# A change to a kernel

A Trainium2 kernel in Tile for eight cores. Each change is traced through the code before it is run; then its result is given, and at the end why.

## The inputs

From the reference program:

~~~python
kernel_name = 'mk_seq_postln_d1_jaxref_r8_f4312d'
~~~

The reference program's inputs, by name, type and shape, before any split over the cores:

~~~text
L0_attn_x: bfloat16 [8, 512, 128]
L0_attn_w_attn: bfloat16 [128, 384]
L0_attn_b_attn: bfloat16 [384]
L0_attn_w_proj: bfloat16 [128, 128]
L0_attn_b_proj: bfloat16 [128]
L0_ffn_router_w: bfloat16 [128, 8]
L0_ffn_expert_bias: bfloat16 [8]
L0_ffn_w1: bfloat16 [8, 128, 128]
L0_ffn_w2: bfloat16 [8, 128, 128]
L0_ffn_w3: bfloat16 [8, 128, 128]
L0_ffn_sw1: bfloat16 [128, 128]
L0_ffn_sw2: bfloat16 [128, 128]
L0_ffn_sw3: bfloat16 [128, 128]
~~~

## The kernel

This version passes the check below. Lines that stand in the diff are not repeated here, as marked.

~~~python
# ... lines 1 to 4 stand in the diff
BF = mybir.dt.bfloat16
AF = mybir.ActivationFunctionType
# ... lines 7 to 15 stand in the diff
    nc = tc.nc
    out = outs[0]
# ... lines 18 to 29 stand in the diff
        wa = cp.tile([128, 384], BF, name="wa")
        nc.scalar.dma_start(out=wa[:], in_=ins["L0_attn_w_attn"][:, :])
        S.preload_act_table_set("silu_and_others")
        ba = cp.tile([1, 384], BF, name="ba")
        nc.sync.dma_start(out=ba[:], in_=ins["L0_attn_b_attn"][:].unsqueeze(0))
        wpj = cp.tile([128, 128], BF, name="wpj")
        nc.sync.dma_start(out=wpj[:], in_=ins["L0_attn_w_proj"][:, :])
        bpj = cp.tile([1, 128], BF, name="bpj")
        nc.sync.dma_start(out=bpj[:], in_=ins["L0_attn_b_proj"][:].unsqueeze(0))
        rwb = cp.tile([128, 8], BF, name="rwb")
        nc.sync.dma_start(out=rwb[:], in_=ins["L0_ffn_router_w"][:, :])
        ebb = cp.tile([128, 8], BF, name="ebb")
        nc.sync.dma_start(out=ebb[:], in_=ins["L0_ffn_expert_bias"][:].unsqueeze(0).to_broadcast([128, 8]))
        w1 = cp.tile([128, 9, 128], BF, name="w1")
        w3 = cp.tile([128, 9, 128], BF, name="w3")
        w2 = cp.tile([128, 9, 128], BF, name="w2")
        for t, a, b in ((w1, "L0_ffn_w1", "L0_ffn_sw1"), (w3, "L0_ffn_w3", "L0_ffn_sw3"), (w2, "L0_ffn_w2", "L0_ffn_sw2")):
            nc.sync.dma_start(out=t[:, 0:8, :], in_=ins[a].rearrange("e d h -> d e h"))
            nc.sync.dma_start(out=t[:, 8, :], in_=ins[b][:, :])
        zer = cp.tile([128, 512], BF, name="zer")
        V.memset(zer[:].bitcast(U32), 0)
        ident = cp.tile([128, 128], BF, name="ident")
# ... lines 52 to 59 stand in the diff
        G.affine_select(out=sel[:], in_=sel[:], pattern=[[16, 8]], compare_op=ALU.is_ge, fill=0.0, base=9, channel_multiplier=-1)
        hm = cp.tile([128, 8], F32, name="hm")
        G.memset(hm[:], 1.0)
        G.affine_select(out=hm[:], in_=hm[:], pattern=[[-16, 8]], compare_op=ALU.is_ge, fill=0.0, base=0, channel_multiplier=1)
        G.affine_select(out=hm[:], in_=hm[:], pattern=[[16, 8]], compare_op=ALU.is_ge, fill=0.0, base=15, channel_multiplier=-1)
        ones = cp.tile([128, 128], BF, name="ones")
        G.memset(ones[:], 1.0)
        maskr = cp.tile([128, 128], BF, name="maskr")
        G.memset(maskr[:], 0.0)
        G.affine_select(out=maskr[:], in_=maskr[:], pattern=[[-1, 128]], compare_op=ALU.is_ge, fill=NEG, base=0, channel_multiplier=1)
        wqk = cp.tile([128, 2, 16, 16], BF, name="wqk")
        V.memset(wqk[:].bitcast(U32), 0)
        brow = cp.tile([128, 2, 16, 16], BF, name="brow")
        V.memset(brow[:].bitcast(U32), 0)
        V.memset(brow[0:1, 1, :, 8:10], -1.0)
        for i in (1, 0):
            V.tensor_copy(wqk[:, i, :, 0:8], wa[:, 128 * i : 128 * i + 128].rearrange("p (h d) -> p h d", d=8))
        for i in (1, 0):
            V.tensor_copy(brow[0:1, i, :, 0:8], ba[:, 128 * i : 128 * i + 128].rearrange("p (h d) -> p h d", d=8))
        ssum = cp.tile([128, 1], F32, name="ssum")
# ... lines 80 to 129 stand in the diff
        rec = cp.tile([128, 16, 8], F32, name="rec")
        for j in range(8):
            G.memset(rec[:, :, j : j + 1], 1.0 / (j + 1))
        tts = [None] * 4
        for i in (3, 2, 1, 0):
            t = cp.tile([128, 16, 16], BF, name=f"tt{i}")
            G.memset(t[:].bitcast(U32), 0)
            tts[i] = t
        va = cp.tile([128, 4, 16, 9], BF, name="va")
        G.memset(va[:], 1.0)
        identf = cp.tile([128, 128], F32, name="identf")
        G.tensor_copy(identf[:], ident[:])
        mhalf = cp.tile([128, 1], F32, name="mhalf")
        G.memset(mhalf[:], -0.5)
        rwf = cp.tile([128, 8], F32, name="rwf")
# ... lines 145 to 325 stand in the diff
~~~

## The check

Each version is built for the chip and then run in the instruction-level simulator with its race detector on. The run must end, and the outputs must be finite and agree with the reference within bounds. A version can fail by a data race, a semaphore race, a deadlock, NaN or inf, wrong values, a read of memory that it has not written, or a refusal by the build. The simulator fills memory that was never written with NaN and refuses most reads of bytes that still belong to an earlier tile. Tile gives a tile its slot at its first write; tiles of one tag take their slots in the order in which the code first writes them, while other ready work may be reordered; a deadlock over slots is found when the kernel is built. The race detector takes semaphore waits and drains, with what follows from them, as order. Queue order serves between TensorE's matmuls and transposes, except in the row-tile case below; on another engine it does not order a compute instruction's write after an earlier compute instruction's read, whatever the distance. It also counts as data races, when nothing orders them, two engines on one PSUM bank and 32-partition quadrant, reads included; two matmuls from different row tiles of one tiling mode into one bank and quadrant; and two Pool instructions in which different Q7 cores both read or both write the same 16 partitions, the cores being counted from each operand's start partition. A wait on an engine's compute instruction covers its earlier compute instructions. Most reads of SBUF or PSUM bytes last written under another tensor's name are refused, padding included.

## Change 1, to the kernel above

~~~diff
--- before.py
+++ after.py
@@ -1,4 +1,3 @@
-import itertools
 import math
 from concourse import mybir
 F32 = mybir.dt.float32
@@ -7,9 +6,94 @@
 ALU = mybir.AluOpType
 AX = mybir.AxisListType
 NEG = -1.0e30
-ORDER = [("r", 2), ("c", 3), ("r", 1), ("c", 2), ("f", 3), ("r", 0), ("c", 1), ("f", 2), ("c", 0), ("f", 1), ("f", 0)]
-FTAGS = {3: ["misc"], 2: ["misc"], 1: ["misc"], 0: ["z", "c"]}
-BUFS = {"z": 3, "c": 2, "misc": 2}
+SLACK = 60
+ORDER = (3, 2, 1, 0)
+BANKS = {"z": 3, "c": 2, "m": 2, "a": 1}
+def act(n, sb=False, ap=0):
+    return 51 + n / 1.2 + (42 if sb else 0) + 93 * ap
+def dve(n, rate=1, ap=0):
+    return 65 + n / (0.96 * rate) + 60 * ap
+def mm(n):
+    return n * 0.78
+class Bank:
+    def __init__(self, kinds):
+        self.kinds, self.left, self.tile, self.end = kinds, 0, None, 0.0
+    def __getitem__(self, k):
+        return self.tile[k]
+class Op:
+    def __init__(self, engs, fn, banks, wait):
+        self.engs, self.fn, self.banks, self.wait = engs, fn, banks, wait
+        self.deps, self.succ, self.level = [], [], 0.0
+class Plan:
+    SAME = {"V": 127, "S": 100, "G": 100, "T": 0, "D": 0}
+    HOP = 200
+    def __init__(self):
+        self.ops, self.writers = [], {}
+    def add(self, engs, fn, reads=(), writes=(), banks=(), wait=0):
+        op = Op(engs, fn, banks, wait)
+        for r in reads:
+            for w in self.writers.get(r, ()):
+                op.deps.append(w)
+                w.succ.append(op)
+        for w in writes:
+            self.writers.setdefault(w, []).append(op)
+        for b in banks:
+            b.left += 1
+        self.ops.append(op)
+        return op
+    def lag(self, src, dst):
+        return self.SAME[src] if src == dst else self.HOP
+    def run(self, tiles):
+        free = {k: [(0.0, t) for t in v] for k, v in tiles.items()}
+        for op in reversed(self.ops):
+            op.level = min(op.engs.values()) + op.wait + max([s.level + 150 for s in op.succ], default=0)
+        clock = dict.fromkeys("VSGTD", 0.0)
+        busy = dict.fromkeys("VSGTD", 0.0)
+        ready = [op for op in self.ops if not op.deps]
+        missing = {id(op): len(op.deps) for op in self.ops}
+        out = []
+        while ready:
+            cand = []
+            for op in ready:
+                slot = 0.0
+                for b in op.banks:
+                    if b.tile is None:
+                        slot = max(slot, min([f[0] for k in b.kinds for f in free[k]], default=math.inf))
+                if slot == math.inf:
+                    continue
+                best = None
+                for e, c in op.engs.items():
+                    t = max(clock[e], slot, max([d.end + d.wait + self.lag(d.eng, e) for d in op.deps], default=0))
+                    if best is None or t + c < best[0] + best[3]:
+                        best = (t, e, op, c)
+                cand.append(best)
+            if not cand:
+                raise RuntimeError("no instruction can be placed")
+            t0 = min(c[0] for c in cand)
+            eng = next(c[1] for c in cand if c[0] == t0)
+            t, e, op, c = max((c for c in cand if c[1] == eng and c[0] <= t0 + SLACK), key=lambda c: c[2].level)
+            ready.remove(op)
+            op.eng, op.start, op.end = e, t, t + c
+            clock[e] = op.end
+            busy[e] += c
+            for b in op.banks:
+                if b.tile is None:
+                    f = min((f[0], k, i) for k in b.kinds for i, f in enumerate(free[k]))
+                    b.kind = f[1]
+                    b.tile = free[f[1]].pop(f[2])[1]
+                b.left -= 1
+                b.end = max(b.end, op.end)
+                if not b.left:
+                    free[b.kind].append((b.end + self.HOP, b.tile))
+            op.tiles = [b.tile for b in op.banks]
+            out.append(op)
+            for s in op.succ:
+                missing[id(s)] -= 1
+                if not missing[id(s)]:
+                    ready.append(s)
+        assert len(out) == len(self.ops)
+        self.end, self.busy = max(op.end + op.wait for op in out), busy
+        return out
 def input_shard_spec():
     return {"L0_attn_x": (("core_a", "core_b", "hbm"), None, None)}
 def kernel(tc, ins, outs):
@@ -18,12 +102,9 @@
     V, S, G, T = nc.vector, nc.scalar, nc.gpsimd, nc.tensor
     with (
         tc.sbuf_pool(name="const", bufs=1) as cp,
-        tc.sbuf_pool(name="work", bufs=2) as wp,
-        tc.sbuf_pool(name="big", bufs=2) as bp,
         tc.psum_pool(name="ps", bufs=1) as pp,
     ):
-        def misc(n=512):
-            return pp.tile([128, n], F32, name="misc", tag="misc", bufs=2)
+        banks = {k: [pp.tile([128, 512], F32, name=f"{k}{i}") for i in range(n)] for k, n in BANKS.items()}
         U32 = mybir.dt.uint32
         xt = cp.tile([128, 4, 128], BF, name="xt")
         nc.sync.dma_start(out=xt[:], in_=ins["L0_attn_x"][0].rearrange("(t p) c -> p t c", p=128))
@@ -52,8 +133,7 @@
         G.memset(ident[:], 1.0)
         G.affine_select(out=ident[:], in_=ident[:], pattern=[[-1, 128]], compare_op=ALU.is_equal, fill=0.0, base=0, channel_multiplier=1)
         for i in range(5):
-            wm = misc()
-            T.matmul(wm[:], zer[:, 0:128], zer[:], start=True, stop=True)
+            T.matmul(banks["m"][i % 2][:], zer[:, 0:128], zer[:], start=True, stop=True)
         sel = cp.tile([128, 8], F32, name="sel")
         G.memset(sel[:], 1.0)
         G.affine_select(out=sel[:], in_=sel[:], pattern=[[-16, 8]], compare_op=ALU.is_ge, fill=0.0, base=-8, channel_multiplier=1)
@@ -80,50 +160,6 @@
         V.tensor_reduce(out=ssum[:], in_=sel[:], axis=AX.X, op=ALU.add)
         sc = cp.tile([128, 1], F32, name="sc")
         V.tensor_scalar(sc[:], ssum[:], 1.0 - 1.0 / math.sqrt(8.0), 1.0 / math.sqrt(8.0), op0=ALU.mult, op1=ALU.add)
-        xTp = misc()
-        for t in range(4):
-            T.matmul(xTp[:, 128 * t : 128 * t + 128], xt[:, t, :], ident[:], start=True, stop=True)
-        xT = cp.tile([128, 512], BF, name="xT")
-        V.tensor_copy(xT[:, 0:256], xTp[:, 0:256])
-        S.copy(xT[:, 256:512], xTp[:, 256:512])
-        def wcol(i, pk):
-            return wqk[:, i, 8 * pk : 8 * pk + 8, :].rearrange("p h r -> p (h r)")
-        def bcol(i, pk):
-            return brow[:, i, 8 * pk : 8 * pk + 8, :].rearrange("p h r -> p (h r)")
-        def qproj(qt, tt):
-            tag = "z" if tt is None else "c"
-            qp = pp.tile([128, 512], F32, name=tag, tag=tag, bufs=BUFS[tag])[:, 0:256]
-            for pk in range(2):
-                o = qp[:, 128 * pk : 128 * pk + 128]
-                T.matmul(o, wcol(0, pk), xT[:, 128 * qt : 128 * qt + 128], start=True, stop=False)
-                T.matmul(o, bcol(0, pk), ones[:], start=False, stop=tt is None)
-                if tt is not None:
-                    T.matmul(o, tt[:, 8 * pk : 8 * pk + 8, :].rearrange("p h r -> p (h r)"), ident[:], start=False, stop=True)
-            q = wp.tile([128, 2, 128], BF, name="qa", tag="qa", bufs=3)
-            S.activation(q[:].rearrange("p k q -> p (k q)"), qp, AF.Copy, scale=sc[:])
-            return q
-        kbp = pp.tile([128, 512], F32, name="c", tag="c", bufs=2)
-        for pk in range(2):
-            T.matmul(kbp[:, pk : pk + 1], bcol(1, pk), ones[:, 0:1], start=True, stop=True)
-        kb_ = cp.tile([128, 2], F32, name="kb_")
-        V.tensor_copy(kb_[:], kbp[:, 0:2])
-        kT = cp.tile([128, 2, 512], BF, name="kT")
-        kpad = cp.tile([128, 16, 512], BF, name="kpad")
-        def kpads(hs):
-            for h in hs:
-                if h < 3:
-                    V.tensor_scalar(kpad[:, h, :], kT[:, h // 8, :], hm[:, h % 8 : h % 8 + 1], None, op0=ALU.mult)
-                else:
-                    S.activation(kpad[:, h, :], kT[:, h // 8, :], AF.Copy, scale=hm[:, h % 8 : h % 8 + 1])
-        kp0 = pp.tile([128, 512], F32, name="c", tag="c", bufs=2)
-        T.matmul(kp0[:], wcol(1, 0), xT[:], start=True, stop=True)
-        V.tensor_scalar(kT[:, 0, :], kp0[:], kb_[:, 0:1], None, op0=ALU.add)
-        q3 = qproj(3, None)
-        kpads(range(0, 5))
-        kp1 = misc()
-        T.matmul(kp1[:], wcol(1, 1), xT[:], start=True, stop=True)
-        S.activation(kT[:, 1, :], kp1[:], AF.Identity, bias=kb_[:, 1:2])
-        kpads(range(5, 16))
         segm = cp.tile([128, 16, 8], F32, name="segm")
         G.memset(segm[:], 1.0)
         G.memset(segm[:, :, 0:1], 0.0)
@@ -145,181 +181,243 @@
         G.tensor_scalar(rwf[:], rwb[:], 0.5, 0.0, op0=ALU.mult, op1=ALU.add)
         ebf = cp.tile([128, 8], F32, name="ebf")
         G.tensor_copy(ebf[:], ebb[:])
-        tau_t = {}
+        P = Plan()
+        ZC, C_, Z_ = ("z", "c"), ("c",), ("z",)
+        def tile(shape, dt, name):
+            return cp.tile(shape, dt, name="t_" + name)
+        def copy(e, dst, src):
+            S.copy(dst, src) if e == "S" else V.tensor_copy(dst, src)
+        xT = tile([128, 512], BF, "xT")
+        b = Bank(("m",))
+        def f(e, b=b):
+            for t in range(4):
+                T.matmul(b[:, 128 * t : 128 * t + 128], xt[:, t, :], ident[:], start=True, stop=True)
+        P.add({"T": mm(512)}, f, (), ("xTp",), (b,))
+        P.add({"V": dve(256)}, lambda e, b=b: V.tensor_copy(xT[:, 0:256], b[:, 0:256]), ("xTp",), ("xT",), (b,))
+        P.add({"S": act(256)}, lambda e, b=b: S.copy(xT[:, 256:512], b[:, 256:512]), ("xTp",), ("xT",), (b,))
+        def wcol(i, pk):
+            return wqk[:, i, 8 * pk : 8 * pk + 8, :].rearrange("p h r -> p (h r)")
+        def bcol(i, pk):
+            return brow[:, i, 8 * pk : 8 * pk + 8, :].rearrange("p h r -> p (h r)")
+        def qproj(qt, tt):
+            key = ("q", qt, tt is not None)
+            q = tile([128, 2, 128], BF, f"q{qt}{int(tt is not None)}")
+            b = Bank(Z_ if tt is None else C_)
+            def f(e):
+                for pk in range(2):
+                    o = b[:, 128 * pk : 128 * pk + 128]
+                    T.matmul(o, wcol(0, pk), xT[:, 128 * qt : 128 * qt + 128], start=True, stop=False)
+                    T.matmul(o, bcol(0, pk), ones[:], start=False, stop=tt is None)
+                    if tt is not None:
+                        T.matmul(o, tt[:, 8 * pk : 8 * pk + 8, :].rearrange("p h r -> p (h r)"), ident[:], start=False, stop=True)
+            P.add({"T": mm(512 if tt is None else 768)}, f, ("xT",) if tt is None else ("xT", ("tt", qt)), (key + ("p",),), (b,))
+            P.add({"S": act(256, ap=1)}, lambda e: S.activation(q[:].rearrange("p k q -> p (k q)"), b[:, 0:256], AF.Copy, scale=sc[:]), (key + ("p",),), (key,), (b,))
+            return q, key
+        kb_ = tile([128, 2], F32, "kb_")
+        kT = tile([128, 2, 512], BF, "kT")
+        kpad = tile([128, 16, 512], BF, "kpad")
+        b = Bank(C_)
+        def f(e, b=b):
+            for pk in range(2):
+                T.matmul(b[:, pk : pk + 1], bcol(1, pk), ones[:, 0:1], start=True, stop=True)
+        P.add({"T": 60}, f, (), ("kbp",), (b,))
+        P.add({"V": 70}, lambda e, b=b: V.tensor_copy(kb_[:], b[:, 0:2]), ("kbp",), ("kb",), (b,))
+        for pk in range(2):
+            b = Bank(("m", "c"))
+            P.add({"T": mm(512)}, lambda e, b=b, pk=pk: T.matmul(b[:], wcol(1, pk), xT[:], start=True, stop=True), ("xT",), (("kp", pk),), (b,))
+            def f(e, b=b, pk=pk):
+                if e == "V":
+                    V.tensor_scalar(kT[:, pk, :], b[:], kb_[:, pk : pk + 1], None, op0=ALU.add)
+                else:
+                    S.activation(kT[:, pk, :], b[:], AF.Identity, bias=kb_[:, pk : pk + 1])
+            P.add({"V": dve(512, ap=1), "S": act(512, ap=1)}, f, (("kp", pk), "kb"), (("kT", pk),), (b,))
+        for h in range(16):
+            def f(e, h=h):
+                m = hm[:, h % 8 : h % 8 + 1]
+                if e == "V":
+                    V.tensor_scalar(kpad[:, h, :], kT[:, h // 8, :], m, None, op0=ALU.mult)
+                else:
+                    S.activation(kpad[:, h, :], kT[:, h // 8, :], AF.Copy, scale=m)
+            P.add({"V": dve(512, 4, 1)} if h < 3 else {"S": act(512, True, 1)}, f, (("kT", h // 8),), (("kpad", h),))
         def rpass(qt):
             n = 128 * (qt + 1)
-            q = q3 if qt == 3 else qproj(qt, None)
-            m8 = wp.tile([128, 16, 8], F32, name="m8", tag="m8", bufs=3)
+            q, qk = qproj(qt, None)
+            m8 = tile([128, 16, 8], F32, f"m8{qt}")
             for h in range(16):
-                z = pp.tile([128, 512], F32, name="z", tag="z", bufs=3)
-                T.matmul(z[:, 0:n], q[:, h // 8, :], kpad[:, h, 0:n], start=True, stop=False)
-                T.matmul(z[:, n - 128 : n], ident[:], maskr[:], start=False, stop=True)
-                V.max(out=m8[:, h, :], in_=z[:, 0:n])
-            cs = wp.tile([128, 16, 8], F32, name="cs", tag="cs", bufs=3)
+                b = Bank(Z_)
+                def f(e, h=h, b=b):
+                    T.matmul(b[:, 0:n], q[:, h // 8, :], kpad[:, h, 0:n], start=True, stop=False)
+                    T.matmul(b[:, n - 128 : n], ident[:], maskr[:], start=False, stop=True)
+                P.add({"T": mm(n + 128)}, f, (qk, ("kpad", h)), (("z", qt, h),), (b,))
+                P.add({"V": dve(n)}, lambda e, h=h, b=b: V.max(out=m8[:, h, :], in_=b[:, 0:n]), (("z", qt, h),), (("m8", qt),), (b,))
+            cs = tile([128, 16, 8], F32, f"cs{qt}")
+            cd = tile([128, 16, 8], F32, f"cd{qt}")
+            tau = tile([128, 16], F32, f"tau{qt}")
+            tt = tts[qt]
             fl = lambda t: t[:].rearrange("p h k -> p (h k)")
-            V.tensor_tensor_scan(out=fl(cs), data0=fl(segm), data1=fl(m8), initial=0.0, op0=ALU.mult, op1=ALU.add)
-            cd = wp.tile([128, 16, 8], F32, name="cd", tag="cd", bufs=3)
-            V.scalar_tensor_tensor(out=fl(cd), in0=fl(cs), scalar=-1.0, in1=fl(rec), op0=ALU.add, op1=ALU.mult)
-            tau = wp.tile([128, 16], F32, name="tau", tag="tau", bufs=3)
-            V.tensor_reduce(out=tau[:], in_=cd[:], axis=AX.X, op=ALU.max)
-            tt = tts[qt]
-            V.tensor_copy(tt[:, :, 8], tau[:])
-            V.tensor_tensor(out=tt[:, :, 9], in0=tau[:], in1=tt[:, :, 8], op=ALU.subtract)
-        y_t = {}
+            P.add({"V": 316}, lambda e: V.tensor_tensor_scan(out=fl(cs), data0=fl(segm), data1=fl(m8), initial=0.0, op0=ALU.mult, op1=ALU.add), (("m8", qt),), (("cs", qt),))
+            P.add({"V": 202}, lambda e: V.scalar_tensor_tensor(out=fl(cd), in0=fl(cs), scalar=-1.0, in1=fl(rec), op0=ALU.add, op1=ALU.mult), (("cs", qt),), (("cd", qt),))
+            P.add({"V": 202}, lambda e: V.tensor_reduce(out=tau[:], in_=cd[:], axis=AX.X, op=ALU.max), (("cd", qt),), (("tau", qt),))
+            P.add({"V": 82}, lambda e: V.tensor_copy(tt[:, :, 8], tau[:]), (("tau", qt),), (("th", qt), ("tt", qt)))
+            P.add({"V": 82}, lambda e: V.tensor_tensor(out=tt[:, :, 9], in0=tau[:], in1=tt[:, :, 8], op=ALU.subtract), (("th", qt),), (("tt", qt),))
+        ys = {}
         def cpass(qt):
             nb = qt + 1
             n = 128 * nb
-            q = qproj(qt, tts[qt])
-            p = bp.tile([128, 16, nb, 128], BF, name="p", tag="p")
-            gg = bp.tile([128, 16, nb, 128], BF, name="gg", tag="gg")
-            av = pp.tile([128, 16, 2, 9], F32, name="av", tag="av", bufs=1)
-            T.matmul(av[:].rearrange("p h a d -> p (h a d)"), zer[:, 0:128], zer[:, 0:288], start=True, stop=False, skip_group_check=True)
+            q, qk = qproj(qt, tts[qt])
+            p = tile([128, 16, nb, 128], BF, f"p{qt}")
+            gg = tile([128, 16, nb, 128], BF, f"gg{qt}")
+            a = Bank(("a",))
+            av = lambda: a[:, 0:288].rearrange("p (h a d) -> p h a d", h=16, a=2)
+            P.add({"T": mm(288)}, lambda e: T.matmul(a[:, 0:288], zer[:, 0:128], zer[:, 0:288], start=True, stop=False, skip_group_check=True), (qk,), (("av0", qt),), (a,))
             hb = 512 // n
             for j in range(4):
+                hs = range(4 * j, 4 * j + 4)
                 for h0 in range(4 * j, 4 * j + 4, hb):
-                    c = pp.tile([128, 512], F32, name="c", tag="c", bufs=2)
-                    for i in range(hb):
-                        h = h0 + i
-                        for kb in range(nb):
-                            T.matmul(c[:, i * n + 128 * kb : i * n + 128 * kb + 128], kpad[:, h, 128 * kb : 128 * kb + 128], q[:, h // 8, :], start=True, stop=True)
-                    S.activation(p[:, h0 : h0 + hb].rearrange("p h k q -> p (h k q)"), c[:, 0 : hb * n], AF.Relu)
+                    b = Bank(C_)
+                    def f(e, h0=h0, b=b):
+                        for i in range(hb):
+                            h = h0 + i
+                            for kb in range(nb):
+                                T.matmul(b[:, i * n + 128 * kb : i * n + 128 * kb + 128], kpad[:, h, 128 * kb : 128 * kb + 128], q[:, h // 8, :], start=True, stop=True)
+                    P.add({"T": mm(hb * n)}, f, (qk,) + tuple(("kpad", h) for h in range(h0, h0 + hb)), (("c", qt, h0),), (b,))
+                    P.add({"S": act(hb * n)}, lambda e, h0=h0, b=b: S.activation(p[:, h0 : h0 + hb].rearrange("p h k q -> p (h k q)"), b[:, 0 : hb * n], AF.Relu), (("c", qt, h0),), (("pr", qt, j),), (b,))
                 dg = p[:, 4 * j : 4 * j + 4, qt, :]
-                G.affine_select(out=dg, in_=dg, pattern=[[0, 4], [1, 128]], compare_op=ALU.is_ge, fill=0.0, base=0, channel_multiplier=-1)
-                V.tensor_scalar(
-                    gg[:, 4 * j : 4 * j + 4].rearrange("p h k q -> p (h k q)"),
-                    p[:, 4 * j : 4 * j + 4].rearrange("p h k q -> p (h k q)"),
-                    0.0, None, op0=ALU.is_gt,
+                P.add({"G": 579}, lambda e, dg=dg: G.affine_select(out=dg, in_=dg, pattern=[[0, 4], [1, 128]], compare_op=ALU.is_ge, fill=0.0, base=0, channel_multiplier=-1), (("pr", qt, j),), (("p", qt, j),))
+                pj, gj = (t[:, 4 * j : 4 * j + 4].rearrange("p h k q -> p (h k q)") for t in (p, gg))
+                P.add({"V": dve(4 * n, 4)}, lambda e, pj=pj, gj=gj: V.tensor_scalar(gj, pj, 0.0, None, op0=ALU.is_gt), (("p", qt, j),), (("gg", qt, j),))
+                for i, (src, key) in enumerate(((p, ("p", qt, j)), (gg, ("gg", qt, j)))):
+                    def f(e, hs=hs, i=i, src=src):
+                        for h in hs:
+                            for kb in range(nb):
+                                T.matmul(av()[:, h, i, :], src[:, h, kb, :], va[:, kb, h, :], start=False, stop=False, skip_group_check=True)
+                    P.add({"T": 27 * 4 * nb}, f, (key, ("av0", qt), "va"), (("av", qt),), (a,))
+            cnt, rc, dl = (tile([128, 16], F32, f"{nm}{qt}") for nm in ("cnt", "rc", "dl"))
+            yc = tile([128, 16, 8], F32, f"yc{qt}")
+            y = tile([128, 16, 8], BF, f"y{qt}")
+            k = lambda nm: (nm, qt)
+            P.add({"V": 81}, lambda e: V.tensor_scalar(cnt[:], av()[:, :, 1, 8], 1.0, None, op0=ALU.max), (k("av"),), (k("cnt"),), (a,))
+            P.add({"V": 169}, lambda e: V.reciprocal(rc[:], cnt[:]), (k("cnt"),), (k("rc"),))
+            P.add({"V": 85}, lambda e: V.scalar_tensor_tensor(out=dl[:], in0=av()[:, :, 0, 8], scalar=-1.0, in1=rc[:], op0=ALU.add, op1=ALU.mult), (k("rc"),), (k("dl"),), (a,))
+            P.add({"V": 202}, lambda e: V.tensor_tensor(out=yc[:], in0=av()[:, :, 1, 0:8], in1=dl[:].unsqueeze(2).to_broadcast([128, 16, 8]), op=ALU.mult), (k("dl"),), (k("yc"),), (a,))
+            P.add({"V": 202}, lambda e: V.tensor_tensor(out=y[:], in0=av()[:, :, 0, 0:8], in1=yc[:], op=ALU.subtract), (k("yc"),), (k("y"),), (a,))
+            ys[qt] = y
+        def layernorm(dst, src, rk, wk, tag):
+            st, mv, ve, rs = (tile([128, w_], F32, f"{nm}{tag}") for nm, w_ in (("st", 6), ("mv", 2), ("ve", 1), ("rs", 1)))
+            P.add({"V": 202}, lambda e: V.bn_stats(out=st[:], in_=src), (rk,), (("st", tag),))
+            P.add({"V": 75}, lambda e: V.bn_aggr(out=mv[:], in_=st[:]), (("st", tag),), (("mv", tag),))
+            P.add({"G": 151}, lambda e: G.tensor_scalar(ve[:], mv[:, 1:2], 1e-5, 1.0, op0=ALU.add, op1=ALU.mult), (("mv", tag),), (("ve", tag),))
+            P.add({"G": 505}, lambda e: G.tensor_tensor(out=rs[:], in0=ve[:], in1=mhalf[:], op=ALU.pow), (("ve", tag),), (("rs", tag),))
+            P.add({"V": 256}, lambda e: V.tensor_scalar(dst, src, mv[:, 0:1], rs[:, 0:1], op0=ALU.subtract, op1=ALU.mult), (("rs", tag),), (wk,))
+        colls = []
+        def ffn(qt):
+            M = ("m",) if qt else ("m", "z", "c")
+            k = lambda nm: (nm, qt)
+            y = ys[qt]
+            def tl(nm, shape, dt=F32):
+                return tile([128] + shape, dt, f"{nm}{qt}")
+            b0, b1, b2, b3 = (Bank(M) for _ in range(4))
+            yT = tl("yT", [128], BF)
+            P.add({"T": mm(128)}, lambda e: T.matmul(b0[:, 0:128], y[:].rearrange("p h d -> p (h d)"), ident[:], start=True, stop=True), (k("y"),), (k("yTp"),), (b0,))
+            P.add({"S": act(128), "V": dve(128)}, lambda e: copy(e, yT[:], b0[:, 0:128]), (k("yTp"),), (k("yT"),), (b0,))
+            P.add({"T": mm(128)}, lambda e: T.matmul(b1[:, 0:128], yT[:], wpj[:], start=True, stop=True), (k("yT"),), (k("a"),), (b1,))
+            ar = tl("ar", [128])
+            P.add({"V": 202}, lambda e: V.tensor_tensor(out=ar[:], in0=b1[:, 0:128], in1=xres[:, qt, :], op=ALU.add), (k("a"), "xres"), (k("ar"),), (b1,))
+            x1 = tl("x1", [128])
+            layernorm(x1[:], ar[:], k("ar"), k("x1"), f"a{qt}")
+            P.add({"T": 213}, lambda e: T.transpose(b2[:, 0:128], x1[:], identf[:]), (k("x1"),), (k("x1p"),), (b2,))
+            x1b = tl("x1b", [128], BF)
+            x1f = tl("x1f", [128])
+            P.add({"S": act(128), "V": dve(128)}, lambda e: copy(e, x1f[:], b2[:, 0:128]), (k("x1p"),), (k("x1f"),), (b2,))
+            P.add({"S": act(128), "V": dve(128)}, lambda e: copy(e, x1b[:], b2[:, 0:128]), (k("x1p"),), (k("x1b"),), (b2,))
+            P.add({"T": 60}, lambda e: T.matmul(b3[:, 0:8], x1f[:], rwf[:], start=True, stop=True), (k("x1f"),), (k("lg"),), (b3,))
+            nm, es, er = (tl(n_, [1]) for n_ in ("nm", "es", "er"))
+            th, den, rd, ee, sb, s8, w0 = (tl(n_, [8]) for n_ in ("th", "den", "rd", "e", "sb", "s8", "w0"))
+            w = tl("w", [8], BF)
+            lg = lambda: b3[:, 0:8]
+            P.add({"V": 73}, lambda e: V.tensor_reduce(out=nm[:], in_=lg(), axis=AX.X, op=ALU.max, negate=True), (k("lg"),), (k("nm"),), (b3,))
+            P.add({"S": 151}, lambda e: S.activation(th[:], lg(), AF.Tanh, bias=nm[:]), (k("nm"),), (k("th"),), (b3,))
+            P.add({"V": 73}, lambda e: V.tensor_scalar(den[:], th[:], -1.0, 1.0, op0=ALU.mult, op1=ALU.add), (k("th"),), (k("den"),))
+            P.add({"V": 119}, lambda e: V.reciprocal(rd[:], den[:]), (k("den"),), (k("rd"),))
+            P.add({"V": 77}, lambda e: V.scalar_tensor_tensor(out=ee[:], in0=th[:], scalar=1.0, in1=rd[:], op0=ALU.add, op1=ALU.mult, accum_out=es[:]), (k("rd"),), (k("e"),))
+            P.add({"V": 75}, lambda e: V.reciprocal(er[:], es[:]), (k("e"),), (k("er"),))
+            P.add({"V": 138}, lambda e: V.scalar_tensor_tensor(out=sb[:], in0=ee[:], scalar=er[:, 0:1], in1=ebf[:], op0=ALU.mult, op1=ALU.add), (k("er"),), (k("sb"),))
+            P.add({"V": 77}, lambda e: V.max(out=s8[:], in_=sb[:]), (k("sb"),), (k("s8"),))
+            P.add({"V": 138}, lambda e: V.scalar_tensor_tensor(out=w0[:], in0=sb[:], scalar=s8[:, 1:2], in1=ee[:], op0=ALU.is_ge, op1=ALU.mult), (k("s8"),), (k("w0"),))
+            P.add({"V": 133}, lambda e: V.tensor_scalar(w[:], w0[:], er[:, 0:1], None, op0=ALU.mult), (k("w0"),), (k("w"),))
+            u = tl("u", [9, 128], BF)
+            for gi in (2, 0, 1):
+                h1, h3 = Bank(M), Bank(M)
+                si = tile([128, 384], BF, f"si{qt}{gi}")
+                def f(e, gi=gi, b=h1, wt=w1):
+                    for i in range(3):
+                        T.matmul(b[:, 128 * i : 128 * i + 128], wt[:, 3 * gi + i, :], x1b[:], start=True, stop=True)
+                P.add({"T": mm(384)}, f, (k("x1b"),), (k("h1%d" % gi),), (h1,))
+                P.add({"S": act(384)}, lambda e, b=h1, si=si: S.activation(si[:], b[:, 0:384], AF.Silu), (k("h1%d" % gi),), (k("si%d" % gi),), (h1,))
+                P.add({"T": mm(384)}, lambda e, gi=gi, b=h3, f=f: f(e, gi, b, w3), (k("x1b"), k("h1%d" % gi)), (k("h3%d" % gi),), (h3,))
+                P.add(
+                    {"V": 469},
+                    lambda e, gi=gi, b=h3, si=si: V.tensor_tensor(out=u[:, 3 * gi : 3 * gi + 3, :].rearrange("p e q -> p (e q)"), in0=b[:, 0:384], in1=si[:], op=ALU.mult),
+                    (k("h3%d" % gi), k("si%d" % gi)), (k("u%d" % gi),), (h3,),
                 )
-                for h in range(4 * j, 4 * j + 4):
-                    for i, src in enumerate((p, gg)):
-                        for kb in range(nb):
-                            T.matmul(av[:, h, i, :], src[:, h, kb, :], va[:, kb, h, :], start=False, stop=False, skip_group_check=True)
-            cnt = wp.tile([128, 16], F32, name="cnt", tag="cnt")
-            V.tensor_scalar(cnt[:], av[:, :, 1, 8], 1.0, None, op0=ALU.max)
-            rc = wp.tile([128, 16], F32, name="rc", tag="rc")
-            V.reciprocal(rc[:], cnt[:])
-            dl = wp.tile([128, 16], F32, name="dl", tag="dl")
-            V.scalar_tensor_tensor(out=dl[:], in0=av[:, :, 0, 8], scalar=-1.0, in1=rc[:], op0=ALU.add, op1=ALU.mult)
-            yc = wp.tile([128, 16, 8], F32, name="yc", tag="yc")
-            V.tensor_tensor(out=yc[:], in0=av[:, :, 1, 0:8], in1=dl[:].unsqueeze(2).to_broadcast([128, 16, 8]), op=ALU.mult)
-            y = wp.tile([128, 16, 8], BF, name="y", tag="y")
-            V.tensor_tensor(out=y[:], in0=av[:, :, 0, 0:8], in1=yc[:], op=ALU.subtract)
-            y_t[qt] = y
-        def layernorm(dst, src, tag):
-            st = wp.tile([128, 6], F32, name="st", tag="st" + tag)
-            V.bn_stats(out=st[:], in_=src)
-            mv = wp.tile([128, 2], F32, name="mv", tag="mv" + tag)
-            V.bn_aggr(out=mv[:], in_=st[:])
-            ve = wp.tile([128, 1], F32, name="ve", tag="ve" + tag)
-            G.tensor_scalar(ve[:], mv[:, 1:2], 1e-5, 1.0, op0=ALU.add, op1=ALU.mult)
-            rs = wp.tile([128, 1], F32, name="rs", tag="rs" + tag)
-            G.tensor_tensor(out=rs[:], in0=ve[:], in1=mhalf[:], op=ALU.pow)
-            V.tensor_scalar(dst, src, mv[:, 0:1], rs[:, 0:1], op0=ALU.subtract, op1=ALU.mult)
-        def ffn(qt, tags):
-            cyc = itertools.cycle(tags)
-            def ps(n):
-                tag = next(cyc)
-                return pp.tile([128, 512], F32, name=tag, tag=tag, bufs=BUFS[tag])[:, 0:n]
-            y = y_t[qt]
-            yTp = ps(128)
-            T.matmul(yTp, y[:].rearrange("p h d -> p (h d)"), ident[:], start=True, stop=True)
-            yT = wp.tile([128, 128], BF, name="yT", tag="yT")
-            S.copy(yT[:], yTp)
-            a = ps(128)
-            T.matmul(a, yT[:], wpj[:], start=True, stop=True)
-            ar = wp.tile([128, 128], F32, name="ar", tag="ar")
-            V.tensor_tensor(out=ar[:], in0=a, in1=xres[:, qt, :], op=ALU.add)
-            x1 = wp.tile([128, 128], F32, name="x1", tag="x1")
-            layernorm(x1[:], ar[:], "1")
-            x1p = ps(128)
-            T.transpose(x1p, x1[:], identf[:])
-            x1b = wp.tile([128, 128], BF, name="x1b", tag="x1b")
-            V.tensor_copy(x1b[:], x1p)
-            x1f = wp.tile([128, 128], F32, name="x1f", tag="x1f")
-            S.copy(x1f[:], x1p)
-            lg = ps(8)
-            T.matmul(lg, x1f[:], rwf[:], start=True, stop=True)
-            def sm(nm, n=8):
-                return wp.tile([128, n], F32, name=nm, tag=nm)
-            nm = sm("nm", 1)
-            V.tensor_reduce(out=nm[:], in_=lg, axis=AX.X, op=ALU.max, negate=True)
-            th = sm("th")
-            S.activation(th[:], lg, AF.Tanh, bias=nm[:])
-            den = sm("den")
-            V.tensor_scalar(den[:], th[:], -1.0, 1.0, op0=ALU.mult, op1=ALU.add)
-            rd = sm("rd")
-            V.reciprocal(rd[:], den[:])
-            e = sm("e")
-            es = sm("es", 1)
-            V.scalar_tensor_tensor(out=e[:], in0=th[:], scalar=1.0, in1=rd[:], op0=ALU.add, op1=ALU.mult, accum_out=es[:])
-            er = sm("er", 1)
-            V.reciprocal(er[:], es[:])
-            sb = sm("sb")
-            V.scalar_tensor_tensor(out=sb[:], in0=e[:], scalar=er[:, 0:1], in1=ebf[:], op0=ALU.mult, op1=ALU.add)
-            s8 = sm("s8")
-            V.max(out=s8[:], in_=sb[:])
-            w0 = sm("w0")
-            V.scalar_tensor_tensor(out=w0[:], in0=sb[:], scalar=s8[:, 1:2], in1=e[:], op0=ALU.is_ge, op1=ALU.mult)
-            w = wp.tile([128, 8], BF, name="w", tag="w")
-            V.tensor_scalar(w[:], w0[:], er[:, 0:1], None, op0=ALU.mult)
-            u = wp.tile([128, 9, 128], BF, name="u", tag="u")
-            for gi in (2, 0, 1):
-                h1 = ps(384)
-                h3 = ps(384)
-                for i in range(3):
-                    e_ = 3 * gi + i
-                    T.matmul(h1[:, 128 * i : 128 * i + 128], w1[:, e_, :], x1b[:], start=True, stop=True)
-                for i in range(3):
-                    e_ = 3 * gi + i
-                    T.matmul(h3[:, 128 * i : 128 * i + 128], w3[:, e_, :], x1b[:], start=True, stop=True)
-                si = wp.tile([128, 384], BF, name="si", tag="si")
-                S.activation(si[:], h1, AF.Silu)
-                V.tensor_tensor(out=u[:, 3 * gi : 3 * gi + 3, :].rearrange("p e q -> p (e q)"), in0=h3, in1=si[:], op=ALU.mult)
-            wb = wp.tile([128, 8, 128], BF, name="wb", tag="wb")
-            ap_ = None
+            wb = tl("wb", [8, 128], BF)
+            uw = tl("uw", [8, 128], BF)
             for hb in range(2):
-                wbp = ps(512)
-                for i in range(4):
-                    T.matmul(wbp[:, 128 * i : 128 * i + 128], w[:, 4 * hb + i : 4 * hb + i + 1].to_broadcast([128, 128]), ident[:], start=True, stop=True)
-                S.copy(wb[:, 4 * hb : 4 * hb + 4, :].rearrange("p e q -> p (e q)"), wbp)
-            uw = wp.tile([128, 8, 128], BF, name="uw", tag="uw")
-            ap_ = ps(128)
-            T.matmul(ap_, u[:, 8, :], w2[:, 8, :], start=True, stop=False)
+                b = Bank(M)
+                def f(e, hb=hb, b=b):
+                    for i in range(4):
+                        T.matmul(b[:, 128 * i : 128 * i + 128], w[:, 4 * hb + i : 4 * hb + i + 1].to_broadcast([128, 128]), ident[:], start=True, stop=True)
+                P.add({"T": mm(512)}, f, (k("w"),), (k("wbp%d" % hb),), (b,))
+                P.add({"S": act(512)}, lambda e, hb=hb, b=b: S.copy(wb[:, 4 * hb : 4 * hb + 4, :].rearrange("p e q -> p (e q)"), b[:]), (k("wbp%d" % hb),), (k("wb%d" % hb),), (b,))
+                us = tuple(k("u%d" % g) for g in range(3) if 3 * g < 4 * hb + 4 and 3 * g + 3 > 4 * hb)
+                P.add({"V": 332}, lambda e, hb=hb: V.tensor_tensor(out=uw[:, 4 * hb : 4 * hb + 4, :], in0=u[:, 4 * hb : 4 * hb + 4, :], in1=wb[:, 4 * hb : 4 * hb + 4, :], op=ALU.mult), us + (k("wb%d" % hb),), (k("uw%d" % hb),))
+            o = Bank(M)
+            P.add({"T": mm(128)}, lambda e: T.matmul(o[:, 0:128], u[:, 8, :], w2[:, 8, :], start=True, stop=False), (k("u2"), k("wb0"), k("wb1")), (k("o"),), (o,))
             for hb in range(2):
-                V.tensor_tensor(out=uw[:, 4 * hb : 4 * hb + 4, :], in0=u[:, 4 * hb : 4 * hb + 4, :], in1=wb[:, 4 * hb : 4 * hb + 4, :], op=ALU.mult)
-                for i in range(4 * hb, 4 * hb + 4):
-                    T.matmul(ap_, uw[:, i, :], w2[:, i, :], start=False, stop=i == 7)
-            acc = wp.tile([128, 128], F32, name="acc", tag="acc")
-            V.tensor_tensor(out=acc[:], in0=ap_, in1=x1[:], op=ALU.add)
-            mine = wp.tile([128, 128], BF, name="mine", tag="mine", bufs=4)
-            layernorm(mine[:], acc[:], "2")
-            every = wp.tile([128, 8, 128], BF, name="every", tag="every", bufs=4)
-            with tc.collective(replica_groups=[list(range(8))], shared_outs=[every[:]], sems=1) as cc:
-                (recv,) = cc.sems
-                inc = cc.remote_dma_broadcast_einops(every[:], mine[:], remote_sem=recv, repeat="R p f -> S p R f")
-                cc.wait_inc(recv, inc, acquire=[every[:]])
-            nc.sync.dma_start(out=out.rearrange("b (t p) c -> t p b c", p=128)[qt], in_=every[:])
-        rpass(3)
-        vp = misc()
+                def f(e, hb=hb):
+                    for i in range(4 * hb, 4 * hb + 4):
+                        T.matmul(o[:, 0:128], uw[:, i, :], w2[:, i, :], start=False, stop=i == 7)
+                P.add({"T": mm(512)}, f, (k("uw%d" % hb), k("o")), (k("o%d" % hb),), (o,))
+            acc = tl("acc", [128])
+            P.add({"V": 202}, lambda e: V.tensor_tensor(out=acc[:], in0=o[:, 0:128], in1=x1[:], op=ALU.add), (k("o0"), k("o1")), (k("acc"),), (o,))
+            mine = tl("mine", [128], BF)
+            layernorm(mine[:], acc[:], k("acc"), k("mine"), f"b{qt}")
+            every = tl("every", [8, 128], BF)
+            def f(e):
+                with tc.collective(replica_groups=[list(range(8))], shared_outs=[every[:]], sems=1) as cc:
+                    (recv,) = cc.sems
+                    inc = cc.remote_dma_broadcast_einops(every[:], mine[:], remote_sem=recv, repeat="R p f -> S p R f")
+                    cc.wait_inc(recv, inc, acquire=[every[:]])
+            P.add({"G": 300}, f, (k("mine"),), (k("every"),), wait=1500)
+            P.add({"D": 357}, lambda e: nc.sync.dma_start(out=out.rearrange("b (t p) c -> t p b c", p=128)[qt], in_=every[:]), (k("every"),), (), wait=4500)
+        b = Bank(("m",))
+        def f(e, b=b):
+            for t in range(4):
+                T.matmul(b[:, 128 * t : 128 * t + 128], xT[:, 128 * t : 128 * t + 128], wa[:, 256:384], start=True, stop=True)
+        P.add({"T": mm(512)}, f, ("xT",), ("vp",), (b,))
+        P.add({"S": act(512)}, lambda e, b=b: S.copy(va[:, :, :, 0:8], b[:].rearrange("p (t h d) -> p t h d", t=4, d=8)), ("vp",), ("va",), (b,))
+        bvr = tile([128, 128], BF, "bvr")
+        xres = tile([128, 4, 128], F32, "xres")
+        bres = tile([128, 128], F32, "bres")
+        b = Bank(("m",))
+        P.add({"T": 107}, lambda e, b=b: T.matmul(b[:, 0:128], ba[:, 256:384], ones[0:1, :], start=True, stop=True), (), ("bvp",), (b,))
+        P.add({"S": act(128)}, lambda e, b=b: S.copy(bvr[:], b[:, 0:128]), ("bvp",), ("bvr",), (b,))
+        b = Bank(("m",))
+        def f(e, b=b):
+            T.matmul(b[:, 0:128], bvr[:], wpj[:], start=True, stop=False)
+            T.matmul(b[:, 0:128], ones[0:1, :], bpj[:], start=False, stop=True)
+        P.add({"T": 214}, f, ("bvr",), ("bp",), (b,))
+        P.add({"S": act(128)}, lambda e, b=b: S.copy(bres[:], b[:, 0:128]), ("bp",), ("bres",), (b,))
         for t in range(4):
-            T.matmul(vp[:, 128 * t : 128 * t + 128], xT[:, 128 * t : 128 * t + 128], wa[:, 256:384], start=True, stop=True)
-        S.copy(va[:, :, :, 0:8], vp[:].rearrange("p (t h d) -> p t h d", t=4, d=8))
-        bvr = cp.tile([128, 128], BF, name="bvr")
-        xres = cp.tile([128, 4, 128], F32, name="xres")
-        bvp = misc(128)
-        T.matmul(bvp[:], ba[:, 256:384], ones[0:1, :], start=True, stop=True)
-        S.copy(bvr[:], bvp[:])
-        bp_ = misc(128)
-        T.matmul(bp_[:], bvr[:], wpj[:], start=True, stop=False)
-        T.matmul(bp_[:], ones[0:1, :], bpj[:], start=False, stop=True)
-        bres = cp.tile([128, 128], F32, name="bres")
-        S.copy(bres[:], bp_[:])
-        for t in range(4):
-            G.tensor_tensor(out=xres[:, t, :], in0=xt[:, t, :], in1=bres[:], op=ALU.add)
-        for step, qt in ORDER:
-            if step == "r":
-                rpass(qt)
-            elif step == "c":
-                cpass(qt)
-            else:
-                ffn(qt, FTAGS[qt])
+            P.add({"G": 300}, lambda e, t=t: G.tensor_tensor(out=xres[:, t, :], in0=xt[:, t, :], in1=bres[:], op=ALU.add), ("bres",), ("xres",))
+        for qt in ORDER:
+            rpass(qt)
+            cpass(qt)
+            ffn(qt)
+        order = P.run(banks)
+        print('PLAN', P.end, P.busy)
+        with tc.manual_schedule():
+            for op in order:
+                for b, t in zip(op.banks, op.tiles):
+                    b.tile = t
+                op.fn(op.eng)
~~~

### Trace

**Step 1, hunks in order.**
- Imports: `itertools` goes, `math` stays.
- Module head: `ORDER` becomes `(3, 2, 1, 0)`. `BANKS` lists 3 z, 2 c, 2 m and 1 a. `Bank`, `Op` and `Plan` form a list scheduler that runs in Python.
- Pools: `wp`, `bp` and `misc` go. Eight PSUM tiles `z0..a0` live for the whole kernel.
- Warm-up matmuls write `banks["m"][i % 2]`.
- The immediate xT, q, k and kpad code goes and returns as `P.add` entries.
- rpass, cpass, layernorm, ffn, the va/bres/xres block and the main loop become planned operations. They are emitted in plan order inside `tc.manual_schedule()`.

**Step 2, PSUM space and tags.** Each tile is `[128, 512]` F32, which is 2048 bytes or one bank. 3+2+2+1 = 8 banks, 16 KiB, exactly full. Do the comprehension's tiles share a slot in a `bufs=1` pool? The passing code makes `tt3..tt0` with `name=f"tt{i}"` in one `bufs=1` pool and keeps all four live, so a distinct name gives a distinct tag.

**Step 3, SBUF names and space.** Every new tile is `"t_" + name`. Candidates for a clash are `w`+qt (`t_w0..t_w3`) against `w0`+qt (`t_w00..t_w03`), `x1`+qt against `x1b`/`x1f`, `q{qt}{0|1}`, and `si{qt}{gi}`. All differ, and the prefix keeps them apart from the weights `w1`, `w2`, `w3`.
Bytes per partition: p is 4096·(4+3+2+1) = 40960, and gg is the same. kpad 16384, kT 2048, xT 1024, weights 6912, other constants about 12000, xres/bres/bvr 2816, q 4096, m8/cs/cd 6144, y/yc 3072, u 9216, wb and uw 16384, si 12·768 = 9216, every 8192, four F32 rows 8192, yT/x1b/mine 3072, small ones about 4000. The sum is near 195000 against about 208 KiB. It fits with over 15 KiB spare.

**Step 4, does the plan ever place a reader before its writer?** `add` looks up `self.writers` at the time of the call, so a writer must be added earlier. `"va"`, `"bres"` and `"xres"` are added before the `for qt in ORDER` loop, and kpad, kT and kb before that. In the loop, `rpass` precedes `cpass`, so `("tt", qt)` has both writers (columns 8 and 9) before `qproj(qt, tts[qt])` reads it. `("m8", qt)` collects 16 writers before the scan. `("pr", qt, j)` has four writers for qt=3 (hb=1), two for qt=1 (hb=2) and one for qt=0 (hb=4). The mask reads all of them, and gg and the AV matmuls read the mask's key.

ffn's implicit reads: x1 in `acc` comes long before u; `er` in `w` goes through w0, s8 and sb; `es` goes through `("e")`; `mv` in the final layernorm operation goes through ve and rs. For uw, g is 0 and 1 at hb=0 (3<4), and 1 and 2 at hb=1 (6>4, 6<8). Experts 0-3 and 4-7 are covered. Each key closes.

**Step 5, closures.** A late-bound `b` would send work to the wrong bank. The loops bind `b=b`, `h=h`, `gi=gi`, `h0=h0`, `f=f`. `qproj` uses a local `b` that is set once. ffn's plain lambdas use b0..b3 and `o`, which are never rebound, and `ee` avoids the lambda's argument `e`. In cpass `hb` and `nb` are constants. The h3 lambda calls `f(e, gi, b, w3)` with its own f bound. Nothing leaks.

**Step 6, bank lifetimes.** Could a bank be handed on while still in use? `left` counts the operations naming the bank. For a: av0, 8 AV operations, cnt, dl, yc and y, which is all that touch it; rc does not. For o: o, o0, o1, acc. b2: transpose and two copies. b3: matmul, nm, th. The bank returns to `free` only after the last of these is placed, so in emitted order the next `start=True` follows every old read. Because the tile object is the same, Tile sees the write-after-read and adds the wait. x1f and x1b may be read on ScalarE and VectorE from one bank; Tile serializes two engines in a bank within a tensor, as it must for the halves of xT.

**Step 7, accumulation bits.** AV accumulates with `start=False` in any order after av0 zeroed columns 0..287, and each AV operation depends on `("av0", qt)`. The Trainium skill's PSUM page says a `first_mm` clears the whole bank in the written quadrants. That would hurt if another group began inside bank a, but Bank `a` is exclusive from av0 to y.
For o, could o1 with its `stop` at i=7 come before o0? uw0 and uw1 have equal levels, wb0 is queued before wb1, and `succ` lists put o0 first, so ties favour o0. The same skill page gives `last_mm` no observable effect on hardware, so on a chip the sum would survive either order.

**Step 8, can the planner raise "no instruction can be placed"?** Most holders free their bank without needing another. The exception is o, which may hold an m bank while u0 or u1 still need h1/h3 banks. One o leaves one m bank: h1, Silu, then h3, u through it. Two o's from different qt would block both. o's level is about 100+150 above o0's, while h3's carries a further u and uw (over 1300), so a ready h takes the contested bank before o. With equal slot time the `max` by level prefers h. A jam needs an unusual tie; no concrete path to it appears, although the full timing cannot be run by hand.

**Step 9, emission.** Placement order respects the plan's dependencies even where start times cross engines, and every engine's queue is a subsequence of one topological order, so, with each tile in a tag of its own, in-order queues cannot wait in a ring. The behaviour of `manual_schedule` beyond that is not printed.

**Step 10, the collectives.** Each qt has its own `every` and `mine`, and all eight cores compute the same plan from the same constants. They meet the four collectives in the same order. The Pool wait holds later Pool work only until peers send, and none of the sends depends on Pool work placed after that wait. The DMA to `out` reads key `every` after it.

**Step 11, unwritten bytes.** z columns 0..n-1 are written by the first matmul, and the c bank's 0..hb·n-1 by hb·nb blocks of 128. Silu reads 0:384 of three blocks, bank b3's 0:8 is written by the logits matmul, and kbp's 0:2 by two matmuls. `rec`, `segm`, `tts` and `va` are set before the manual block. No gap.

**Step 12, forecast.** The riskiest access is reuse of a named PSUM bank by a new group. It is closed by `if not b.left: free[b.kind].append(...)` together with tracking on the same tile. What remains is planner starvation of the m banks and the unseen rules of the manual block. A pass is expected.

Verdict before the run: it passes the check (chance of passing: 83 in 100).

### Result

The version passed the check.

## Why change 1 passed

A near version deadlocked:

~~~text
concourse.bass_interp.DeadlockException: Deadlock detected!
Tile w3_239 (needed by I-1327, InstTensorScalarPtr from kernel.py::347) is waiting for a slot of tag 'w3' (without tag= or offset=, a tile's tag is its name) of pool 'const' (bufs=1); all of that tag's slots are held by w3_124.
If the tiles on a line above must be live at the same time, raise bufs= for their tag or give some of them another tag.
Core 0, ins I-1334, InstTensorReduce from kernel.py::338 deadlocked waiting for instruction I-1327, InstTensorScalarPtr from kernel.py::347 to start in instruction I-1334
[cut]
~~~

From that version to this one:

~~~diff
--- before.py
+++ after.py
@@ -185,5 +185,5 @@
         ZC, C_, Z_ = ("z", "c"), ("c",), ("z",)
         def tile(shape, dt, name):
-            return cp.tile(shape, dt, name=name)
+            return cp.tile(shape, dt, name="t_" + name)
         def copy(e, dst, src):
             S.copy(dst, src) if e == "S" else V.tensor_copy(dst, src)
~~~

`tile` passes a name and no tag. The message gives the deciding rule: "without tag= or offset=, a tile's tag is its name", and pool `const` has `bufs=1`. Two tiles of one name therefore want one slot. The easiest place to break this is the router weight in `ffn`: `w = tl("w", [8], BF)` builds the name from `f"{nm}{qt}"`, which for `qt` 3, 2 and 1 gives `w3`, `w2` and `w1`. The expert weights already carry those names (`w3 = cp.tile([128, 9, 128], BF, name="w3")`).

In the near version, `cp.tile(shape, dt, name=name)` made the `qt=3` router weight wait for the slot held by `w3_124`. That slot cannot be released while later query tiles still have `f(e, gi, b, w3)` matmuls to run. The needed write, an `InstTensorScalarPtr` (likely `V.tensor_scalar(w[:], w0[:], er[:, 0:1], ...)`), never starts. The `InstTensorReduce` behind it waits too, and with it the work those matmuls depend on (likely; the rest of the message is cut).

The prefix in `name="t_" + name` makes these `t_w3`, `t_w2` and `t_w1`. No other generated names coincide. The slots are then distinct, and the tiles add up to about 195000 of about 212,800 bytes. Clashes on `w1` and `w2` were not reported, since the run stopped at `w3`.

On a chip. No chip run of this version is shown, and a pass in the simulator leaves that open.

The trace in hindsight. The forecast was right. Step 3 decided it: it listed `t_w0..t_w3` and noted that the prefix keeps them apart from the weights `w1`, `w2`, `w3`, the exact collision of the near version. Its byte sum recounts to about 194700, so it holds.

Step 10 is false: "The Pool wait holds later Pool work only until peers send". `cc.wait_inc` here executes nothing and holds no engine. Later accesses of `every`, named in `acquire=`, wait for the count.

Step 8 ended on a likelihood, that a jam "needs an unusual tie". The pass settles it for this plan: `P.run(banks)` placed every operation. Its claim that `o` is the exception is incomplete: bank `a` too is held from `av0` to `y` while the matmuls that feed its AV operations still need c banks. Step 9 rested on `manual_schedule`, whose rules are not printed; the build went through.

To carry over. When a change moves tiles into a `bufs=1` pool under generated names with no tag, expand every name for every loop value and compare it with the names of tiles already living in that pool, long-lived weights first.
